# A change to a kernel

A Trainium2 kernel in Tile for eight cores. Each change is traced through the code before it is run; then its result is given, and at the end why.

## The inputs

From the reference program:

~~~python
kernel_name = 'mk_adaln_d1_jaxref_r4_e1c3d7'
~~~

The reference program's inputs, by name, type and shape, before any split over the cores:

~~~text
L0_attn_X: bfloat16 [4, 1024, 512]
L0_attn_Wq: bfloat16 [512, 512]
L0_attn_bq: bfloat16 [512]
L0_attn_Wk: bfloat16 [512, 512]
L0_attn_bk: bfloat16 [512]
L0_attn_Wv: bfloat16 [512, 512]
L0_attn_bv: bfloat16 [512]
L0_attn_Wo: bfloat16 [512, 512]
L0_attn_bo: bfloat16 [512]
L0_ffn_gate_w: bfloat16 [512, 64]
L0_ffn_bias: bfloat16 [64]
L0_ffn_w_gate: bfloat16 [64, 512, 192]
L0_ffn_w_up: bfloat16 [64, 512, 192]
L0_ffn_w_down: bfloat16 [64, 192, 512]
L0_ffn_ws_gate: bfloat16 [512, 192]
L0_ffn_ws_up: bfloat16 [512, 192]
L0_ffn_ws_down: bfloat16 [192, 512]
L0_c: bfloat16 [4, 512]
L0_wmod: bfloat16 [512, 3072]
~~~

## The kernel

This version passes the check below. Parts that the changes do not touch are left out, as marked.

~~~python
import numpy as np
import ml_dtypes
from concourse import mybir, bass
F32 = mybir.dt.float32
BF = mybir.dt.bfloat16
F16 = mybir.dt.float16
I32 = mybir.dt.int32
U32 = mybir.dt.uint32
ACT = mybir.ActivationFunctionType
OP = mybir.AluOpType
AX = mybir.AxisListType
GRP = [list(range(8))]
ALL8 = ("core_a", "core_b", "hbm")
def input_shard_spec():
    return {
        "L0_attn_X": (("core_a", "core_b"), None, None),
        "L0_attn_Wq": ("hbm", None),
        "L0_attn_Wk": ("hbm", None),
        "L0_attn_Wv": ("hbm", None),
        "L0_attn_bq": ("hbm",),
        "L0_attn_bk": ("hbm",),
        "L0_attn_bv": ("hbm",),
# ... lines 23 to 26 left out
    }
from concourse.libnrt import CoreAddress, get_dma_mask_from_physical, logical_to_physical_core_id
def exchange(tc, out, in_, rearrange=None, repeat=None):
    with tc.collective(replica_groups=GRP, shared_outs=[out], sems=1) as cc:
        (recv,) = cc.sems
        n = cc.remote_dma_broadcast_einops(out, in_, remote_sem=recv, rearrange=rearrange, repeat=repeat)
        cc.wait_inc(recv, n, acquire=[out])
def kernel(tc, ins, outs):
# ... lines 35 to 41 left out
    def const(pool, name, arr, dt, eng=None):
        npdt = {F32: np.float32, BF: bfnp, F16: np.float16}[dt]
        t = nc.inline_tensor(np.ascontiguousarray(arr.astype(npdt)), name="c_" + name)
        s = pool.tile(list(arr.shape), dt, name=name)
        (eng or nc.sync).dma_start(s[:], t[:])
        return s
    import contextlib
    import itertools
    with contextlib.ExitStack() as st:
        keep = st.enter_context(tc.sbuf_pool(name="keep", bufs=1))
        ps = st.enter_context(tc.psum_pool(name="ps", bufs=2))
        dram = st.enter_context(tc.tile_pool(name="dram", bufs=1, space=bass.MemoryType.DRAM))
        def psm():
            return ps.tile([128, 512], F32, name="sm", bufs=3)
        modb = keep.tile([128, 4, 2048], F32, name="modb")
        x_all = keep.tile([128, 8, 512], BF, name="x_all")
        WoT = keep.tile([128, 4, 512], BF, name="WoT")
        o_ab = keep.tile([128, 2, 8, 256], BF, name="o_ab")
# ... lines 60 to 67 left out
        mh = keep.tile([128, 8], F32, name="mh")
        nc.vector.memset(mh[:], -0.5)
        wz = p0.tile([128, 512], BF, name="wz")
        nc.vector.memset(wz[:], 0.0)
        dmy2 = p0.tile([128, 8], F32, name="dmy2")
        nc.scalar.activation(dmy2[:], mh[:], ACT.Exp)
        c_sb = p0.tile([4, 512], BF, name="c_sb")
        nc.sync.dma_start(c_sb[:], g["c"][:, :])
        qi = np.arange(128)
        NEG = -1e30
# ... lines 78 to 80 left out
        x_sb = p00.tile([128, 8, 512], BF, name="x_sb")
        xr = g["X"][0].rearrange("(t p) d -> p t d", p=128)
        nc.sync.dma_start(x_sb[:, 0:2], xr[:, 0:2])
        wm = p00.tile([128, 4, 384], BF, name="wm")
# ... lines 85 to 88 left out
        for nm in ("Wk", "Wq", "Wv"):
            w_sb[nm] = p00.tile([128, 2, 512], BF, name=nm + "s")
            nc.sync.dma_start(w_sb[nm][:], g[nm][:, :].rearrange("(o p) d -> p o d", p=128))
        bqk = p0.tile([128, 2, 2], BF, name="bqk")
# ... lines 93 to 95 left out
        if_ = keep.tile([128, 128], F32, name="if_")
        ih = keep.tile([128, 128], F16, name="ih")
        nc.gpsimd.tensor_copy(if_[:], ib)
        nc.gpsimd.tensor_copy(ih[:], ib)
        dmy = p0.tile([128, 8], F32, name="dmy")
        nc.gpsimd.memset(dmy[:], 1.0)
        nc.gpsimd.tensor_tensor(dmy[:], dmy[:], mh[:], OP.pow)
        warm = ps.tile([128, 512], F32, name="tr", bufs=1)
# ... lines 104 to 107 left out
        pt = ps.tile([128, 4, 4], BF, name="sm", bufs=3)
        for i in range(4):
            nc.tensor.transpose(pt[:, i, :], c_sb[:, i * 128:i * 128 + 128], ib[0:4, 0:4])
        cT = p0.tile([128, 16], F32, name="cT")
        nc.vector.tensor_copy(cT[:], pt[:].rearrange("p k b -> p (k b)"))
        e0 = p0.tile([128, 16], F32, name="e0")
        nc.scalar.activation(e0[:], cT[:], ACT.Exp, scale=-1.0)
# ... lines 115 to 117 left out
        sT = p0.tile([128, 2, 16], BF, name="sT")
# ... lines 119 to 125 left out
        mod_mine = p0.tile([128, 12], F32, name="mod_mine")
        nc.vector.tensor_copy(mod_mine[:], pm[:, 0:12])
        modT = p0.tile([128, 8, 12], F32, name="modT")
        exchange(tc, modT[:], mod_mine[:], repeat="R p f -> S p R f")
        mv = modT[:].rearrange("p r f -> p (r f)").rearrange("p (c b) -> p c b", b=4)
        sc1 = p0.tile([128, 8, 5], F32, name="sc1")
        nc.vector.memset(sc1[:], 0.0)
        nc.vector.tensor_copy(sc1[:, :, 0:4], mv[:, 0:8, :])
        scb = p0.tile([128, 8, 1], F32, name="scb")
        nc.vector.tensor_copy(scb[:], sc1[:, :, bass.ds(my_b, 1)])
        nc.vector.tensor_scalar(scb[:, 4:8, :], scb[:, 4:8, :], 1.0, None, op0=OP.add)
        sah = p0.tile([128, 4, 2], BF, name="sah")
        nc.vector.tensor_copy(sah[:, :, 0:1], scb[:, 0:4, :])
        nc.vector.tensor_tensor(sah[:, :, 1:2], scb[:, 0:4, :], sah[:, :, 0:1], OP.subtract)
        mf = keep.tile([128, 4, 4, 4], F32, name="mf")
        t0 = p0.tile([128, 4, 4], F32, name="t0")
# ... lines 142 to 149 left out
        pf = ps.tile([128, 512], F32, name="tr", bufs=1)
        nc.tensor.transpose(pf[0:64, 0:128], mf[:].rearrange("p s b k -> p (s b k)"), if_[:])
        mfT = p0.tile([64, 128], F32, name="mfT")
        nc.vector.tensor_copy(mfT[:], pf[0:64, 0:128])
        moddram = dram.tile([4, 4, 512], F32, name="moddram")
# ... lines 155 to 163 left out
        for nm in ("Wk", "Wq", "Wv"):
            wt = p0.tile([128, 4, 256], BF, name=nm + "T")
            pt = ps.tile([128, 4, 256], BF, name="sm", bufs=3)
            for k in range(4):
                for o in range(2):
                    nc.tensor.transpose(pt[:, k, o * 128:o * 128 + 128], w_sb[nm][:, o, k * 128:k * 128 + 128], ib)
            nc.scalar.copy(wt[:], pt[:])
            wT[nm] = wt
        st6 = p0.tile([128, 8, 6], F32, name="st6")
        mvr = p0.tile([128, 8, 2], F32, name="mvr")
        rstd = p0.tile([128, 8], F32, name="rstd")
        nmr = p0.tile([128, 8], F32, name="nmr")
        hhi = [p0.tile([128, 4, 512], F16, name=f"hhi{n}") for n in range(2)]
        hlo = [p0.tile([128, 4, 512], F16, name=f"hlo{n}") for n in range(2)]
        xn = [p00.tile([128, 512], F32, name="xn", bufs=8) for t in range(8)]
        for n in range(2):
            for t in range(4 * n, 4 * n + 4):
                nc.vector.bn_stats(st6[:, t, :], x_sb[:, t, :])
                nc.vector.bn_aggr(mvr[:, t, :], st6[:, t, :])
            ts = slice(4 * n, 4 * n + 4)
            nc.vector.tensor_scalar(rstd[:, ts], mvr[:, ts, 1], 1e-5, None, op0=OP.add)
            nc.gpsimd.tensor_tensor(rstd[:, ts], rstd[:, ts], mh[:, ts], OP.pow)
            nc.vector.scalar_tensor_tensor(nmr[:, ts], mvr[:, ts, 0], -1.0, rstd[:, ts], OP.mult, OP.mult)
            for t in range(4 * n, 4 * n + 4):
                if t % 2:
                    nc.vector.tensor_scalar(xn[t][:], x_sb[:, t, :], rstd[:, t:t + 1], nmr[:, t:t + 1], op0=OP.mult, op1=OP.add)
                else:
                    nc.scalar.activation(xn[t][:], x_sb[:, t, :], ACT.Identity, scale=rstd[:, t:t + 1], bias=nmr[:, t:t + 1])
            for k in range(4):
                if k % 2 == 0:
                    ptw = ps.tile([128, 2, 512], F32, name="big", bufs=2)
                pt = ptw[:, k % 2, :]
                for t in range(4):
                    nc.tensor.transpose(pt[:, t * 128:t * 128 + 128], xn[4 * n + t][:, k * 128:k * 128 + 128], if_[:])
                nc.scalar.activation(hhi[n][:, k, :], pt, ACT.Identity, scale=scb[:, 4 + k, :])
                nc.vector.scalar_tensor_tensor(hlo[n][:, k, :], pt, scb[:, 4 + k, :], hhi[n][:, k, :], OP.mult, OP.subtract)
        sc = float(32.0 ** -0.25)
        pb = psm()
        for qk, nm in ((0, "Wq"), (1, "Wk")):
            for o in range(2):
                for k in range(4):
                    nc.tensor.matmul(pb[:, (qk * 2 + o) * 2:(qk * 2 + o) * 2 + 2], wT[nm][:, k, o * 128:o * 128 + 128], sah[:, k, :], start=k == 0, stop=k == 3, skip_group_check=True)
        bqs = p0.tile([128, 2, 2], F32, name="bqs")
        nc.vector.tensor_reduce(bqs[:].rearrange("p a b -> p (a b)"), pb[:, 0:8].rearrange("p (a b) -> p a b", b=2), axis=AX.X, op=OP.add)
        nc.vector.tensor_tensor(bqs[:], bqs[:], bqk[:], OP.add)
        nc.vector.tensor_scalar(bqs[:], bqs[:], sc, None, op0=OP.mult)
        sar = p0.tile([128, 4, 2, 128], BF, name="sar")
        for k in range(4):
            nc.gpsimd.tensor_copy(sar[:, k], sah[:, k, :].unsqueeze(2).to_broadcast([128, 2, 128]))
        o_mine = [p1.tile([128, 8, 256], BF, name="o_mine")] * 2
        QS = [p1.tile([128, 4, 1024], F16, name=f"QS{o}") for o in range(2)]
        KS = [p1.tile([128, 4, 1024], F16, name=f"KS{o}") for o in range(2)]
        qn = [p0.tile([128, 1024], F16, name=f"qn{o}") for o in range(2)]
        kn = [p0.tile([128, 1024], F16, name=f"kn{o}") for o in range(2)]
        V = p1.tile([128, 8, 8, 65], F16, name="V")
        ql = [p0.tile([128, 1024], F16, name=f"ql{i}") for i in range(4)]
        one_d = nc.inline_tensor(np.concatenate([np.ones((1, 4096), np.float16), np.zeros((63, 4096), np.float16)]), name="c_one")
        def proj(o, qk, n):
            nm, nat = (("Wq", qn), ("Wk", kn))[qk]
            pq = psm()
            for i in range(8):
                src = hhi[n] if i < 4 else hlo[n]
                nc.tensor.matmul(pq[:], wT[nm][:, i % 4, o * 128:o * 128 + 128], src[:, i % 4, :], start=i == 0, stop=i == 7)
            sl_ = slice(n * 512, n * 512 + 512)
            nc.scalar.activation(nat[o][:, sl_], pq[:], ACT.Identity, scale=sc, bias=bqs[:, qk, o:o + 1])
            q32 = w2.tile([128, 512], F32, name="q32")
            nc.scalar.activation(q32[:], pq[:], ACT.Identity, scale=sc, bias=bqs[:, qk, o:o + 1])
            nc.gpsimd.tensor_tensor(ql[o * 2 + qk][:, sl_], q32[:], nat[o][:, sl_], OP.subtract)
        def stack(o, qk):
            S, nat = ((QS, qn), (KS, kn))[qk]
            lo = ql[o * 2 + qk]
            dh = dram.tile([128, 1024], F16, name=f"dh{o}{qk}")
            dl = dram.tile([128, 1024], F16, name=f"dl{o}{qk}")
            nc.sync.dma_start(dh[:], nat[o][:])
            nc.sync.dma_start(dl[:], lo[:])
            for j, src in enumerate((dh, dl, dh) if qk == 0 else (dh, dh, dl)):
                nc.sync.dma_start(S[o][j * 32:j * 32 + 32, :, :], src[:].rearrange("(h p) f -> p h f", h=4))
        proj(0, 1, 0)
        proj(0, 0, 0)
        nc.gpsimd.memset(V[:, :, :, 32:33], 1.0)
        s00.close()
        patx = contextlib.ExitStack()
        pa_ = patx.enter_context(tc.sbuf_pool(name="pat", bufs=2))
        CHB = [[(0, 512, 512)], [(1, 512, 512)], [(2, 512, 512)], [(3, 512, 512)], [(4, 512, 512)], [(5, 640, 384), (7, 896, 128)]]
        CHA = [[(0, 0, 512)], [(1, 128, 384), (3, 384, 128)], [(2, 256, 256), (6, 768, 256)]]
        ous = [pa_.tile([128, 8, 65], F32, name=f"ou{h}", bufs=1) for h in range(2)]
        for t in ous:
            nc.gpsimd.memset(t[:, 7, 33:65], 0.0)
        def row_max(p, order):
            o, pr = p // 2, p % 2
            for qh in order:
                full = o in stacked
                mx = pa_.tile([128, 2, 4, 2], F32, name=f"mxt{qh}")
                for i in range(4 * qh, 4 * qh + 4):
                    W = 128 * (i + 1)
                    for c0 in range(0, W, 512):
                        w = min(512, W - c0)
                        pp = ps.tile([128, 2, 512], F32, name="big", bufs=2)
                        for h in range(2):
                            r0 = 64 * pr + 32 * h
                            if full:
                                lhs, rhs = QS[o][:, 2 * pr + h, i * 128:i * 128 + 128], KS[o][:, 2 * pr + h, c0:c0 + w]
                            else:
                                lhs, rhs = qn[o][r0:r0 + 32, i * 128:i * 128 + 128], kn[o][r0:r0 + 32, c0:c0 + w]
                            nc.tensor.matmul(pp[:, h, 0:w], lhs, rhs, start=True, stop=True, skip_group_check=True)
                        if c0 + w == W:
                            for h in range(2):
                                nc.tensor.matmul(pp[:, h, w - 128:w], ib, mS, start=False, stop=True, skip_group_check=True)
                        nc.vector.tensor_reduce(mx[:, :, i % 4, c0 // 512], pp[:, :, 0:w], axis=AX.X, op=OP.max)
                        yield 0.07 + 2 * w / 960, mx[0:1, 0, i % 4, c0 // 512:c0 // 512 + 1]
                mneg = pa_.tile([128, 8], F32, name="mneg")
                if qh == 0:
                    nc.vector.tensor_scalar(mneg[:], mx[:].rearrange("p h i c -> p (h i) c")[:, :, 0], -1.0, None, op0=OP.mult)
                else:
                    nc.vector.tensor_reduce(mneg[:], mx[:].rearrange("p h i c -> p (h i) c"), axis=AX.X, op=OP.max, negate=True)
                pp = ps.tile([8, 128], F32, name="tr", bufs=1)
                nc.tensor.transpose(pp[0:8, 0:128], mneg[:], if_[:])
                mr = pa_.tile([8, 128], F16, name="mr")
                nc.scalar.copy(mr[:], pp[0:8, 0:128])
                maxed.add((p, qh))
                for h in range(2):
                    nc.scalar.dma_start(QS[o][96:97, 2 * pr + h, qh * 512:qh * 512 + 512], mr[4 * h:4 * h + 4, :])
        stacked = set()
        maxed = set()
        WAIT = object()
        PTs, loc = {}, {}
        def chunks(p, hh):
            o, pr = p // 2, p % 2
            hd = 2 * pr + hh
            PTs[p, hh] = PT = pa_.tile([128, 9, 512], F16, name="PT", bufs=3)
            for gi, grp in enumerate(CHB + CHA):
                while (p, 1 if gi < 6 else 0) not in maxed:
                    yield WAIT
                pp = psm()
                c0 = 0
                for j, q0, w in grp:
                    nc.tensor.matmul(pp[:, c0:c0 + w], KS[o][:, hd, j * 128:j * 128 + 128], QS[o][:, hd, q0:q0 + w],
                                     start=c0 == 0, stop=True, skip_group_check=True)
                    if q0 == j * 128:
                        nc.tensor.matmul(pp[:, c0:c0 + 128], ib, mT, start=False, stop=True, skip_group_check=True)
                    for q in range(q0, q0 + w, 128):
                        loc[(j, q // 128)] = (gi, c0 + q - q0)
                    c0 += w
                nc.scalar.activation(PT[:, gi, :], pp[:], ACT.Exp)
                yield 0.3
        def pv(p, hh):
            o, pr = p // 2, p % 2
            PT = PTs[p, hh]
            po = psm()
            for i in range(8):
                for j in range(i + 1):
                    gi, q0 = loc[(j, i)]
                    lhs, vv, c = PT[:, gi, q0:q0 + 128], V[:, j, p * 2 + hh, :], i * 65
                    if i < 7:
                        nc.tensor.matmul(po[:, c:c + 65], lhs, vv, start=j == 0, stop=j == i, skip_group_check=True)
                    else:
                        nc.tensor.matmul(po[:, c:c + 33], lhs, vv[:, 0:33], start=j == 0, stop=False, skip_group_check=True)
                        nc.tensor.matmul(po[:, c:c + 32], lhs, vv[:, 33:65], start=False, stop=j == i, skip_group_check=True)
                if i % 2:
                    yield (0.1, 0.2, 0.35, 0.55)[i // 2]
            eng = nc.vector if p == 3 or (p, hh) == (1, 1) else nc.gpsimd
            ou = ous[hh]
            nc.scalar.copy(ou[:].rearrange("p i d -> p (i d)")[:, 0:488], po[:, 0:488])
            rc = pa_.tile([128, 8, 1], F32, name="rc")
            nc.vector.reciprocal(rc[:], ou[:, :, 32:33])
            os_ = pa_.tile([128, 8, 32], F32, name="os_")
            nc.vector.tensor_tensor(os_[:], ou[:, :, 0:32], ou[:, :, 33:65], OP.add)
            c0 = pr * 64 + hh * 32
            nc.vector.tensor_tensor(o_mine[o][:, :, c0:c0 + 32], os_[:], rc[:].to_broadcast([128, 8, 32]), OP.mult)
            o32 = pa_.tile([128, 8, 32], F32, name="o32", bufs=1)
            eng.tensor_tensor(o32[:], os_[:], rc[:].to_broadcast([128, 8, 32]), OP.mult)
            eng.tensor_tensor(o_mine[o][:, :, 128 + c0:160 + c0], o32[:], o_mine[o][:, :, c0:c0 + 32], OP.subtract)
        def step(p, hh, prev):
            m, q = chunks(p, hh), pv(*prev) if prev else iter(())
            for i, v in enumerate(m):
                yield v
                if v is not WAIT and i >= 1:
                    w = next(q, None)
                    if w is not None:
                        yield w
            yield from q
        loads = []
        def gated(src):
            if loads:
                dst, el, dr = loads.pop(0)
                nc.gpsimd.tensor_copy(el, src)
                nc.gpsimd.dma_start(dst, dr)
        steps = [0]
        def weave(main, fill, alpha):
            budget = 0.0
            for d, src in main:
                steps[0] += 1
                if steps[0] > 26:
                    gated(src)
                budget += d * alpha
                while budget > 0.0:
                    c = next(fill, None)
                    if c is None:
                        return
                    if c is WAIT:
                        budget = min(budget, 0.0)
                        break
                    budget -= c
        def vproj():
            pbv = psm()
            for i in range(8):
                nc.tensor.matmul(pbv[:, 0:256], sar[:, i % 4, i // 4, :], wT["Wv"][:, i % 4, :], start=i == 0, stop=i == 7)
            bv2 = p0.tile([128, 256], F32, name="bv2")
            nc.vector.tensor_tensor(bv2[:], pbv[:, 0:256], bv_b[:], OP.add)
            yield 1.0
            for t in range(8):
                pv = psm()
                for i in range(8):
                    src = hhi[t // 4] if i < 4 else hlo[t // 4]
                    nc.tensor.matmul(pv[:, 0:256], src[:, i % 4, (t % 4) * 128:(t % 4) * 128 + 128], wT["Wv"][:, i % 4, :], start=i == 0, stop=i == 7)
                v32 = w2.tile([128, 256], F32, name="v32")
                vh = v32[:].rearrange("p (h d) -> p h d", h=8)
                nc.vector.tensor_tensor(v32[:], pv[:, 0:256], bv2[:], OP.add)
                nc.scalar.copy(V[:, t, :, 0:32], vh)
                nc.gpsimd.tensor_tensor(V[:, t, :, 33:65], vh, V[:, t, :, 0:32], OP.subtract)
                yield 0.53
        def fill0():
            proj(0, 1, 1)
            yield 0.1
            proj(0, 0, 1)
            yield 3.6
            stack(0, 1)
            stack(0, 0)
            stacked.add(0)
            yield from vproj()
            for n in range(2):
                for qk in (1, 0):
                    proj(1, qk, n)
                    yield 2.1
            stack(1, 1)
            stack(1, 0)
            stacked.add(1)
        def maxes():
            for p in range(4):
                yield from row_max(p, (0, 1) if p == 0 else (1, 0))
        for o in range(2):
            nc.sync.dma_start(KS[o][96:128, :, :], one_d[0:32, :])
            nc.sync.dma_start(QS[o][96:128, :, :], one_d[32:64, :])
        bv_b = p0.tile([128, 256], BF, name="bv_b")
        nc.sync.dma_start(bv_b[:], g["bv"][:].unsqueeze(0).to_broadcast([128, 256]))
        main = maxes()
        weave(main, fill0(), 0.8)
        s0.close()
        pw = st.enter_context(tc.sbuf_pool(name="pw", bufs=1, side="right"))
        wg = pw.tile([128, 8, 4, 192], BF, name="wg")
        wu = pw.tile([128, 8, 4, 192], BF, name="wu")
        wd = pw.tile([96, 8, 2, 512], BF, name="wd")
        sg = pw.tile([128, 4, 192], BF, name="sg")
        su = pw.tile([128, 4, 192], BF, name="su")
        sd = pw.tile([96, 2, 512], BF, name="sd")
# ... lines 419 to 433 left out
        dm_e = pad((ae_e[:, None] == np.tile(ar(8), 8)[None, :]) * 1.0)
        dm_a = pad((ae_a[:, None] == np.repeat(ar(12), 8)[None, :]) * 1.0)
        cf = const(pw, "cf", np.concatenate([np.tile(rst.reshape(1, 256), (128, 1)),
                                             np.tile(kbase.reshape(1, 64), (128, 1)), dm_e, dm_a], axis=1), F32)
# ... lines 438 to 444 left out
        gw = keep.tile([128, 4, 64], BF, name="gw")
        bo_b = keep.tile([128, 512], BF, name="bo_b")
        eb_b = keep.tile([128, 64], BF, name="eb_b")
# ... lines 448 to 451 left out
        gwf = keep.tile([128, 4, 64], F32, name="gwf")
        nc.gpsimd.tensor_copy(gwf[:], gw[:])
        ones32 = pat2.tile([128, 128], F32, name="ones32")
        nc.gpsimd.memset(ones32[:], 1.0)
        gp = pat2.tile([128, 4, 4, 64], F32, name="gp")
        gs = pat2.tile([128, 512], F32, name="gs")
        Gh = pw.tile([128, 4, 4, 64], F16, name="Gh")
        Gl = pw.tile([128, 4, 4, 64], F16, name="Gl")
        lgc = pw.tile([128, 2, 4, 64], F32, name="lgc")
        def prep_gp():
            for i, sec in ((1, 1), (0, 2)):
                for b in range(4):
                    nc.gpsimd.tensor_tensor(gp[:, :, b], gwf[:], mf[:, sec, b, :].unsqueeze(2).to_broadcast([128, 4, 64]), OP.mult)
                gk = gp[:].rearrange("p k b e -> p k (b e)")
                if i == 0:
                    nc.gpsimd.tensor_copy(Gh[:], gp[:])
                    nc.gpsimd.tensor_tensor(Gl[:], gp[:], Gh[:], OP.subtract)
                nc.gpsimd.tensor_tensor(gk[:, 0:2], gk[:, 0:2], gk[:, 2:4], OP.add)
                nc.gpsimd.tensor_tensor(gs[:, i * 256:i * 256 + 256], gk[:, 0], gk[:, 1], OP.add)
                yield 0.1
        def prep_router():
            pc = ps.tile([128, 512], F32, name="tr", bufs=1)
            nc.tensor.matmul(pc[:], ones32[:], gs[:], start=True, stop=True)
            nc.vector.tensor_copy(lgc[:].rearrange("p i b e -> p (i b e)"), pc[:])
            yield 1.0
        def zipped(main, side, skip, rate):
            acc = 0.0
            for i, v in enumerate(main):
                yield v
                acc += rate if i >= skip else 0.0
                if acc >= 1.0:
                    acc -= 1.0
                    w = next(side, None)
                    if w is not None:
                        yield w
            yield from side
        nc.sync.dma_start(bo_b[:], g["bo"][:].unsqueeze(0).to_broadcast([128, 512]))
        nc.sync.dma_start(eb_b[:], g["bias"][:].unsqueeze(0).to_broadcast([128, 64]))
        xg = pw.tile([128, 4, 512], F32, name="xg")
        pas = []
        oTs = {}
        def wo_t(b, tag):
            pt = ps.tile([128, 4, 128], BF, name=tag, bufs={"tr": 1, "sm": 3}[tag])
            for k in range(4):
                nc.tensor.transpose(pt[:, k, :], o_all[0][:, 2 * b + k % 2, (k // 2) * 128:(k // 2) * 128 + 128], ib)
            oTs[b] = pw.tile([128, 4, 128], BF, name="oTa", bufs=3)
            nc.scalar.copy(oTs[b][:], pt[:])
        def wo_m(b):
            if b % 2 == 0:
                pas.append(ps.tile([128, 2, 512], F32, name="big", bufs=2))
            for k in range(4):
                nc.tensor.matmul(pas[b // 2][:, b % 2, :], oTs[b][:, k, :], WoT[:, 2 * (k % 2), :], start=k == 0, stop=False, skip_group_check=True)
                if k % 2:
                    yield 0.5
        def half_wo():
            for b in range(3):
                wo_t(b, "sm")
            yield from wo_m(0)
            wo_t(3, "sm")
            for b in range(1, 4):
                yield from wo_m(b)
        def prep_wot():
            for kk in range(2):
                pt = ps.tile([128, 2, 512], BF, name="sm", bufs=3)
                for k in range(2):
                    for o in range(4):
                        nc.tensor.transpose(pt[:, k, o * 128:o * 128 + 128], wo_sb[:, o, (kk * 2 + k) * 128:(kk * 2 + k) * 128 + 128], ib)
                nc.vector.tensor_copy(WoT[:, kk * 2:kk * 2 + 2, :], pt[:])
                yield 0.6
        def prep_xg():
            for b in range(4):
                nc.vector.tensor_tensor(xg[:, b, :], bo_b[:], modb[:, b, 0:512], OP.mult)
                nc.vector.tensor_tensor(xg[:, b, :], xg[:, b, :], x_all[:, 2 * b, :], OP.add)
                yield 0.1
        def fill1():
            prev = None
            for p in range(2):
                for hh in range(2):
                    yield from step(p, hh, prev)
                    prev = (p, hh)
            yield from step(2, 0, prev)
            exchange(tc, o_all[0], o_mine[0][:], rearrange="R p S f -> S p R f")
            yield from zipped(step(2, 1, (2, 0)), itertools.chain(prep_wot(), prep_gp(), prep_xg()), 1, 0.6)
            order = tc.manual_schedule(engines={mybir.EngineType.PE, mybir.EngineType.DVE, mybir.EngineType.Activation})
            order.__enter__()
            yield from zipped(itertools.chain(step(3, 0, (2, 1)), step(3, 1, (3, 0)), pv(3, 1)), prep_router(), 16, 1.0)
            exchange(tc, o_all[1], o_mine[1][:], rearrange="R p S f -> S p R f")
            yield from half_wo()
            order.__exit__(None, None, None)
        fill = fill1()
        weave(main, fill, 0.8)
        while loads:
            dst, el, dr = loads.pop(0)
            nc.gpsimd.dma_start(dst, dr)
        for _ in fill:
            pass
        patx.close()
        s1.close()
        p2 = st.enter_context(tc.sbuf_pool(name="ph2", bufs=1, reuse_waits="tile"))
        v2 = st.enter_context(tc.sbuf_pool(name="v2", bufs=2, reuse_waits="tile"))
        Gts = [p2.tile([128, 6, 512], BF, name=f"Gt{i}") for i in range(3)]
        dmy3 = p2.tile([128, 8], F32, name="dmy3")
        nc.scalar.activation(dmy3[:], mh[:], ACT.Sigmoid)
        x1 = xg
        h2T = p2.tile([128, 4, 4, 128], F16, name="h2T")
        sum1 = p2.tile([128, 4], F32, name="sum1")
        ssq = p2.tile([128, 4], F32, name="ssq")
        nmn = p2.tile([128, 4], F32, name="nmn")
        rs2 = p2.tile([128, 4], F32, name="rs2")
        nm2 = p2.tile([128, 4], F32, name="nm2")
        h2d = dram.tile([4, 8, 128, 512], F16, name="h2d")
        cum = p2.tile([128, 256], F32, name="cum")
        lgp = ps.tile([128, 256], F32, name="tr", bufs=1)
        A = {}
        lgf = sb_ = p2.tile([128, 4, 64], F32, name="sb_")
        bas = tmp = p2.tile([128, 4, 64], F32, name="tmp")
        def s1(b):
            pt = ps.tile([128, 4, 128], BF, name="sm", bufs=3)
            for k in range(4):
                nc.tensor.transpose(pt[:, k, :], o_all[1][:, 2 * b + k % 2, (k // 2) * 128:(k // 2) * 128 + 128], ib)
            A["oT", b] = oT = v2.tile([128, 4, 128], BF, name="oT")
            (nc.vector.tensor_copy if b % 2 else nc.scalar.copy)(oT[:], pt[:])
        def sM(b):
            A["pa", b] = pa = pas[b // 2][:, b % 2, :]
            for k in range(4):
                nc.tensor.matmul(pa, A["oT", b][:, k, :], WoT[:, 2 * (k % 2) + 1, :], start=False, stop=k == 3, skip_group_check=True)
        def sA(b):
            A["xn", b] = t1 = v2.tile([128, 512], F32, name="x2n", bufs=4)
            nc.vector.tensor_tensor(t1[:], A["pa", b], modb[:, b, 0:512], OP.mult)
            c = slice(b, b + 1)
            nc.vector.scalar_tensor_tensor(x1[:, b, :], t1[:], 1.0, xg[:, b, :], OP.mult, OP.add, accum_out=sum1[:, c])
            nc.vector.tensor_scalar(nmn[:, c], sum1[:, c], -1.0 / 512.0, None, op0=OP.mult)
            nc.scalar.activation(t1[:], x1[:, b, :], ACT.Square, bias=nmn[:, c], accum_out=ssq[:, c])
        def sB(b):
            c = slice(b, b + 1)
            nc.vector.tensor_scalar(rs2[:, c], ssq[:, c], 1.0 / 512.0, 1e-5, op0=OP.mult, op1=OP.add)
            nc.gpsimd.tensor_tensor(rs2[:, c], rs2[:, c], mh[:, c], OP.pow)
            nc.gpsimd.tensor_tensor(nm2[:, c], nmn[:, c], rs2[:, c], OP.mult)
        def sT(b):
            A["pt", b] = pt = ps.tile([128, 512], F32, name="sm", bufs=3)
            for k in range(4):
                nc.tensor.transpose(pt[:, k * 128:k * 128 + 128], x1[:, b, k * 128:k * 128 + 128], if_[:])
            A["hi", b] = hi = v2.tile([128, 512], F16, name="xb", bufs=4)
            nc.scalar.copy(hi[:], pt[:])
        def sL(b):
            A["lo", b] = lo = v2.tile([128, 512], F16, name="xb", bufs=4)
            nc.vector.tensor_tensor(lo[:], A["pt", b][:], A["hi", b][:], OP.subtract)
        def sG(b, part):
            for k in range(4):
                w = A[part, b][:, k * 128:k * 128 + 128]
                for q, G in enumerate((Gh, Gl) if part == "hi" else (Gh,)):
                    nc.tensor.matmul(lgp[:, b * 64:b * 64 + 64], w, G[:, k, b, :], start=part == "hi" and k == 0 and q == 0, stop=part == "lo" and k == 3, skip_group_check=True)
        def sX(b):
            nc.scalar.activation(A["xn", b][:], x1[:, b, :], ACT.Identity, scale=rs2[:, b:b + 1], bias=nm2[:, b:b + 1])
        def sF(b):
            nc.vector.scalar_tensor_tensor(bas[:, b, :], lgc[:, 0, b, :], nm2[:, b:b + 1], lgc[:, 1, b, :], OP.mult, OP.add)
            nc.vector.scalar_tensor_tensor(lgf[:, b, :], lgp[:, b * 64:b * 64 + 64], rs2[:, b:b + 1], bas[:, b, :], OP.mult, OP.add)
        def sm(b):
            hm = A["xn", b]
            nc.gpsimd.tensor_tensor(hm[:], hm[:], modb[:, b, 1024:1536], OP.mult)
        def sh(b):
            A["h2", b] = h2 = v2.tile([128, 512], F16, name="h2", bufs=4)
            nc.gpsimd.tensor_tensor(h2[:], A["xn", b][:], modb[:, b, 512:1024], OP.add)
        def s5(b):
            share(b, h2d[b], A["h2", b][:], repeat="R p f -> S R p f")
        def share(i, dst, src, **kw):
            n = cc.remote_dma_broadcast_einops(dst, src, remote_sem=cc.sems[i], **kw)
            cc.wait_inc(cc.sems[i], n, acquire=[dst])
        sa_ = p2.tile([96, 2, 512], BF, name="sa_")
        pgs = {}
        def h2_t(b):
            pt = ps.tile([128, 4, 128], F16, name="sm", bufs=3)
            for k in range(4):
                nc.tensor.transpose(pt[:, k, :], A["h2", b][:, k * 128:k * 128 + 128], ih[:])
            nc.scalar.copy(h2T[:, :, b, :], pt[:])
        def shared(f, u, half):
            if f not in pgs:
                pgs[f] = ps.tile([128, 1024], F32, name="big", bufs=2)
            w, c = (sg, su)[u], u * 512 + half * 256
            for k in range(4):
                nc.tensor.matmul(pgs[f][0:96, c:c + 256], w[:, k, f * 96:f * 96 + 96], h2T[:, k, 2 * half:2 * half + 2].rearrange("p b t -> p (b t)"),
                                 start=k == 0, stop=k == 3, skip_group_check=True)
        sgm = p2.tile([128, 4, 64], F32, name="sgm")
        selR = p2.tile([128, 8, 8, 4], BF, name="selR")
        codeR = p2.tile([128, 8, 8, 4], F32, name="codeR")
        Yd = dram.tile([8, 8, 96, 512], BF, name="Yd")
        selv_r, code_r = selR[:].rearrange("p c e b -> p c (e b)"), codeR[:].rearrange("p c e b -> p c (e b)")
        second = contextlib.ExitStack()
        cc = second.enter_context(tc.collective(replica_groups=GRP, shared_outs=[h2d[b] for b in range(4)] + [selv_r, code_r] + [Yd[q] for q in range(8)], sems=14))
        order = tc.manual_schedule(engines={mybir.EngineType.PE, mybir.EngineType.DVE, mybir.EngineType.Activation, mybir.EngineType.Pool})
        order.__enter__()
        s1(0)
        s1(1)
        s1(2)
        sM(0)
        sM(1)
        s1(3)
        sM(2)
        sA(0)
        sT(0)
        sM(3)
        sA(1)
        sB(0)
        sT(1)
        sG(0, "hi")
        sL(0)
        sX(0)
        sA(2)
        sB(1)
        sG(0, "lo")
        sT(2)
        sG(1, "hi")
        sL(1)
        sm(0)
        sX(1)
        sA(3)
        sB(2)
        sG(1, "lo")
        sT(3)
        sG(2, "hi")
        sL(2)
        sh(0)
        s5(0)
        sF(0)
        sB(3)
        sG(2, "lo")
        sG(3, "hi")
        sL(3)
        sG(3, "lo")
        sm(1)
        sh(1)
        s5(1)
        sF(1)
        sF(2)
        sX(2)
        sF(3)
        nc.scalar.activation(sgm[:], lgf[:], ACT.Sigmoid)
        sX(3)
        sm(2)
        sh(2)
        nc.vector.tensor_tensor(sb_[:], sgm[:], eb_b[:].unsqueeze(1).to_broadcast([128, 4, 64]), OP.add)
        gsv = sb_[:].rearrange("p b (g e) -> p (b g) e", e=8)
        H = p2.tile([128, 32, 4], F32, name="hi4")
        L = p2.tile([128, 32, 4], F32, name="lo4")
        nc.vector.tensor_tensor(H[:], gsv[:, :, 0:4], gsv[:, :, 4:8], OP.max)
        nc.vector.tensor_tensor(L[:], gsv[:, :, 0:4], gsv[:, :, 4:8], OP.min)
        n = 4
        while n > 1:
            n //= 2
            H2 = p2.tile([128, 32, n], F32, name=f"H{n}")
            L2 = p2.tile([128, 32, n], F32, name=f"L{n}")
            M2 = p2.tile([128, 32, n], F32, name=f"M{n}")
            nc.vector.tensor_tensor(M2[:], H[:, :, 0:n], H[:, :, n:2 * n], OP.min)
            nc.vector.tensor_tensor(L2[:], L[:, :, 0:n], L[:, :, n:2 * n], OP.max)
            nc.vector.tensor_tensor(H2[:], H[:, :, 0:n], H[:, :, n:2 * n], OP.max)
            nc.vector.tensor_tensor(L2[:], L2[:], M2[:], OP.max)
            H, L = H2, L2
        gsc = p2.tile([128, 4, 8], F32, name="gsc")
        nc.vector.tensor_tensor(gsc[:], H[:].rearrange("p (b g) o -> p b (g o)", b=4), L[:].rearrange("p (b g) o -> p b (g o)", b=4), OP.add)
        g8 = p2.tile([128, 4, 8], F32, name="g8")
        pen = p2.tile([128, 4, 8], F32, name="pen")
        for b in range(4):
            nc.vector.max(g8[:, b, :], gsc[:, b, :])
        nc.vector.tensor_tensor(pen[:], gsc[:], g8[:, :, 3:4].to_broadcast([128, 4, 8]), OP.is_lt)
        nc.vector.scalar_tensor_tensor(tmp[:].rearrange("p b (g e) -> p (b g) e", e=8), pen[:].rearrange("p b g -> p (b g)").unsqueeze(2).to_broadcast([128, 32, 8]),
                                       -1e30, gsv, OP.mult, OP.add)
        t8 = p2.tile([128, 4, 8], F32, name="t8")
        for b in range(4):
            nc.vector.max(t8[:, b, :], tmp[:, b, :])
        selS = p2.tile([128, 8, 8, 4], BF, name="selS")
        selv = selS[:].rearrange("p g e b -> p b g e")
        for b in range(4):
            nc.vector.tensor_scalar(selv[:, b], tmp[:, b, :].rearrange("p (g e) -> p g e", e=8), t8[:, b, 5:6], None, op0=OP.is_ge)
        h2_t(0)
# ... lines 726 to 735 left out
        smm = p2.tile([128, 4], F32, name="smm")
# ... lines 737 to 745 left out
        pp = ps.tile([128, 2, 256], F32, name="tr", bufs=1)
# ... lines 747 to 754 left out
        pos = p2.tile([128, 256], F32, name="pos")
        nc.vector.tensor_tensor(pos[:].rearrange("p (t e) -> p t e", e=8), cum[:].rearrange("p (e t) -> p t e", e=8), pp[:, 0, 0:256].rearrange("p (t e) -> p t e", e=8), OP.add)
        val = p2.tile([128, 256], F32, name="val")
        nc.vector.scalar_tensor_tensor(v_s(val[:]), v_s(pos[:]), 96.0, ms_, OP.is_lt, OP.mult)
        pv1 = p2.tile([128, 256], F32, name="pv1")
        nc.vector.scalar_tensor_tensor(pv1[:], pos[:], 1.0, val[:], OP.add, OP.mult)
        code = p2.tile([128, 8, 8, 4], F32, name="code")
        nc.scalar.copy(code[:].rearrange("p c e b -> p b (c e)"), v_s(pv1[:]))
        share(5, code_r, code[:].rearrange("p c e b -> p c (e b)"), rearrange="R p S f -> S p R f")
        posi = p2.tile([128, 256], I32, name="posi")
        nc.vector.tensor_scalar(posi[:], pv1[:], -1.0, None, op0=OP.add)
        bmi = p2.tile([128, 256], I32, name="bmi")
        nc.vector.tensor_scalar(bmi[:], posi[:], 7, None, op0=OP.bitwise_and)
        bh = p2.tile([128, 256], F16, name="bh")
        nc.vector.tensor_copy(bh[:], bmi[:])
        ah = p2.tile([128, 256], F16, name="ah")
        nc.vector.tensor_tensor(ah[:], posi[:], bmi[:], OP.subtract)
        oA = p2.tile([128, 32, 12, 8], BF, name="oA")
        Ys = [oA[:].rearrange("p t a e -> p (t a e)")[0:96, i * 512:i * 512 + 512] for i in range(6)] + [p2.tile([96, 512], BF, name=f"Y{i}")[:] for i in (6, 7)]
        oB = p2.tile([128, 32, 8, 8], F16, name="oB")
# ... lines 775 to 779 left out
        for f in range(2):
            ss = v2.tile([128, 512], F32, name="x2n", bufs=4)[0:96, :]
# ... lines 782 to 787 left out
        pr = p2.tile([96, 8, 8], F32, name="pr")
        nc.vector.tensor_tensor(pr[:].rearrange("p j e -> p (j e)"), px[0:96, 0:64], dme, OP.mult)
        slot = p2.tile([96, 8], F32, name="slot")
        nc.vector.tensor_reduce(slot[:], pr[:], axis=AX.X, op=OP.add)
        D = p2.tile([96, 12, 8], F16, name="D")
# ... lines 793 to 795 left out
        idx = p2.tile([96, 8], U32, name="idx")
# ... lines 797 to 800 left out
        B = {}
        def g0(e):
            if e < 4:
                B["xb", e] = xb = v2.tile([128, 512], F16, name="xb", bufs=4)[0:96, :]
            else:
                B["xb", e] = xb = oB[:].rearrange("p t j e -> p (t j e)")[0:96, (e - 4) * 512:(e - 3) * 512]
            nc.gpsimd.indirect_dma_start(out=xb, out_offset=None, in_=h2rows, in_offset=bass.IndirectOffsetOnAxis(ap=idx[:, e:e + 1], axis=0), compute_op=OP.bypass)
        def g0t(e):
            xb = B["xb", e]
            pt = ps.tile([128, 4, 128], F16, name="tr", bufs=1)
            for k in range(4):
                nc.tensor.transpose(pt[:, k, 0:96], xb.rearrange("s (p k) -> s k p", k=4)[:, k, :], ih[0:96, 0:96])
            XT = v2.tile([128, 4, 96], F16, name="XT")
            nc.vector.tensor_copy(XT[:], pt[:, :, 0:96])
            B["XT", e] = XT
        def g1(e):
            XT = B["XT", e]
            B["pg", e] = pg = ps.tile([96, 4, 96], F32, name="big", bufs=2)
            for f in range(4):
                w = wg if f < 2 else wu
                for k in range(4):
                    nc.tensor.matmul(pg[:, f, :], w[:, e, k, (f % 2) * 96:(f % 2) * 96 + 96], XT[:, k, :], start=k == 0, stop=k == 3, skip_group_check=True)
        def g2(e):
            pg = B["pg", e]
            sl = v2.tile([96, 2, 96], F32, name="sl")
            nc.scalar.activation(sl[:], pg[:, 0:2, :], ACT.Sigmoid)
            nc.vector.tensor_tensor(sl[:], sl[:], pg[:, 0:2, :], OP.mult)
            ae = v2.tile([96, 2, 96], BF, name="ae")
# ... lines 829 to 832 left out
            Y = Ys[e]
            nc.scalar.copy(Y, py[0:96, :])
            B["n", e] = cc.remote_dma_broadcast_einops(Yd[e], Y, remote_sem=cc.sems[6 + e], repeat="R p f -> S R p f")
        order = tc.manual_schedule(engines={mybir.EngineType.Pool})
# ... lines 837 to 863 left out
        k8 = p2.tile([128, 4, 8], F32, name="k8")
        for b in range(4):
            nc.vector.max(k8[:, b, :], kk_[:, b, :])
        has = p2.tile([128, 32], BF, name="has")
# ... lines 868 to 870 left out
        fl = p2.tile([1, 32], I32, name="fl")
        nc.vector.tensor_copy(fl[:], pn[0:1, 0:32])
        kidx = p2.tile([128, 4, 8], U32, name="kidx")
        k8c = p2.tile([128, 4, 8], F32, name="k8c")
# ... lines 875 to 878 left out
        eq_ = v2.tile([128, 512], F32, name="x2n", bufs=4)
        eq = eq_[:, 0:384].rearrange("p (k m) -> p k m", k=6)
        wk = p2.tile([128, 4, 6], F32, name="wk")
# ... lines 882 to 893 left out
        C = {}
        def c1(b):
            C["dg", b] = dg = v2.tile([128, 6, 128], BF, name="dg", bufs=3)
            for k in range(6):
                nc.scalar.activation(dg[:, k, :], ib, ACT.Copy, scale=wk[:, b, k:k + 1])
            C["Gt", b] = Gts[(3 - b) % 3]
        def c1g(b, groups):
            Gt = C["Gt", b]
            def fetch(*ks):
                for k in ks:
                    nc.gpsimd.indirect_dma_start(out=Gt[:, k, :], out_offset=None, in_=Yrows, in_offset=bass.IndirectOffsetOnAxis(ap=kidx[:, b, k:k + 1], axis=0), compute_op=OP.bypass)
            for ks in groups:
                with tc.If(flags[b, ks[0]] > 0):
                    fetch(*ks)
        def c2(b):
# ... lines 909 to 914 left out
            t2 = v2.tile([128, 512], F32, name="x2n", bufs=4)
            nc.vector.tensor_tensor(t2[:], po[:], modb[:, b, 1536:2048], OP.mult)
            om = v2.tile([128, 512], BF, name="om", bufs=4)
            nc.vector.tensor_tensor(om[:], t2[:], x1[:, b, :], OP.add)
            C["om", b] = om
            for arm in tc.SwitchCoreId([mybir.EngineType.Pool]):
                r = arm.logical % 8
                to0 = lambda q: logical_to_physical_core_id(arm.logical - r, arm.node_id_4) if q < 0 else get_dma_mask_from_physical(
                    logical_to_physical_core_id(arm.logical - r + q, arm.node_id_4), to0(-1))
                dst = CoreAddress.from_physical(to0(-1))
                if r:
                    cc.remote_dma(oalls[b][:, r, :], om[:], remote_sem=cc.sems[b], pid=dst.pnc, routing_id=dst.rid, dma_engine_mask=to0(r))
                else:
                    if b == 3:
                        cc.wait_entry_barrier(synchronizes=oalls)
                    cc.wait_inc(cc.sems[b], sum(to0(q).bit_count() for q in range(1, 8)), acquire=[oalls[b]])
        def c3(b):
            ob = out[b].rearrange("(r p) f -> p r f", p=128)
            with tc.If(sp_pid == 0):
                nc.sync.dma_start(ob[:, 0], C["om", b][:])
                for r in (slice(1, 5), slice(5, 8)):
                    nc.sync.dma_start(ob[:, r], oalls[b][:, r])
# ... lines 937 to 957 left out
~~~

## The check

Each version is built for the chip and then run in the instruction-level simulator with its race detector on. The run must end, and the outputs must be finite and agree with the reference within bounds. A version can fail by a data race, a semaphore race, a deadlock, NaN or inf, wrong values, a read of memory that it has not written, or a refusal by the build. The simulator fills memory that was never written with NaN and refuses most reads of bytes that still belong to an earlier tile. Tile gives a tile its slot at its first write; tiles of one tag take their slots in the order in which the code first writes them, while other ready work may be reordered; a deadlock over slots is found when the kernel is built. The race detector takes semaphore waits and drains, with what follows from them, as order. Queue order serves between TensorE's matmuls and transposes, except in the row-tile case below; on another engine it does not order a compute instruction's write after an earlier compute instruction's read, whatever the distance. It also counts as data races, when nothing orders them, two engines on one PSUM bank and 32-partition quadrant, reads included; two matmuls from different row tiles of one tiling mode into one bank and quadrant; and two Pool instructions in which different Q7 cores both read or both write the same 16 partitions, the cores being counted from each operand's start partition. A wait on an engine's compute instruction covers its earlier compute instructions. Most reads of SBUF or PSUM bytes last written under another tensor's name are refused, padding included.

## Change 1, to the kernel above

~~~diff
--- before.py
+++ after.py
@@ -245,7 +245,7 @@
         patx = contextlib.ExitStack()
         pa_ = patx.enter_context(tc.sbuf_pool(name="pat", bufs=2))
         CHB = [[(0, 512, 512)], [(1, 512, 512)], [(2, 512, 512)], [(3, 512, 512)], [(4, 512, 512)], [(5, 640, 384), (7, 896, 128)]]
-        CHA = [[(0, 0, 512)], [(1, 128, 384), (3, 384, 128)], [(2, 256, 256), (6, 768, 256)]]
+        CHA = [[(2, 256, 256), (6, 768, 256)], [(0, 0, 512)], [(1, 128, 384), (3, 384, 128)]]
         ous = [pa_.tile([128, 8, 65], F32, name=f"ou{h}", bufs=1) for h in range(2)]
         for t in ous:
             nc.gpsimd.memset(t[:, 7, 33:65], 0.0)
@@ -310,7 +310,7 @@
             o, pr = p // 2, p % 2
             PT = PTs[p, hh]
             po = psm()
-            for i in range(8):
+            for i in (4, 5, 6, 7, 0, 1, 2, 3):
                 for j in range(i + 1):
                     gi, q0 = loc[(j, i)]
                     lhs, vv, c = PT[:, gi, q0:q0 + 128], V[:, j, p * 2 + hh, :], i * 65
@@ -335,9 +335,12 @@
             eng.tensor_tensor(o_mine[o][:, :, 128 + c0:160 + c0], o32[:], o_mine[o][:, :, c0:c0 + 32], OP.subtract)
         def step(p, hh, prev):
             m, q = chunks(p, hh), pv(*prev) if prev else iter(())
+            last = (p, hh) == (3, 1)
+            if last:
+                q = itertools.chain(q, pv(p, hh))
             for i, v in enumerate(m):
                 yield v
-                if v is not WAIT and i >= 1:
+                if v is not WAIT and i >= 1 and not (last and i > 6):
                     w = next(q, None)
                     if w is not None:
                         yield w
@@ -534,7 +537,7 @@
             yield from zipped(step(2, 1, (2, 0)), itertools.chain(prep_wot(), prep_gp(), prep_xg()), 1, 0.6)
             order = tc.manual_schedule(engines={mybir.EngineType.PE, mybir.EngineType.DVE, mybir.EngineType.Activation})
             order.__enter__()
-            yield from zipped(itertools.chain(step(3, 0, (2, 1)), step(3, 1, (3, 0)), pv(3, 1)), prep_router(), 16, 1.0)
+            yield from zipped(itertools.chain(step(3, 0, (2, 1)), step(3, 1, (3, 0))), prep_router(), 16, 1.0)
             exchange(tc, o_all[1], o_mine[1][:], rearrange="R p S f -> S p R f")
             yield from half_wo()
             order.__exit__(None, None, None)
@@ -570,7 +573,7 @@
             for k in range(4):
                 nc.tensor.transpose(pt[:, k, :], o_all[1][:, 2 * b + k % 2, (k // 2) * 128:(k // 2) * 128 + 128], ib)
             A["oT", b] = oT = v2.tile([128, 4, 128], BF, name="oT")
-            (nc.vector.tensor_copy if b % 2 else nc.scalar.copy)(oT[:], pt[:])
+            (nc.vector.tensor_copy if b == 1 else nc.scalar.copy)(oT[:], pt[:])
         def sM(b):
             A["pa", b] = pa = pas[b // 2][:, b % 2, :]
             for k in range(4):
@@ -642,16 +645,16 @@
         order.__enter__()
         s1(0)
         s1(1)
+        sM(0)
         s1(2)
-        sM(0)
         sM(1)
         s1(3)
+        sA(0)
         sM(2)
-        sA(0)
         sT(0)
-        sM(3)
         sA(1)
         sB(0)
+        sM(3)
         sT(1)
         sG(0, "hi")
         sL(0)
~~~

### Trace

1. The diff, hunk by hunk.
 - `CHA`: the group `[(2,256,256),(6,768,256)]` moves from gi 8 to gi 6; `(0,0,512)` becomes gi 7 and `[(1,..),(3,..)]` gi 8. Touches `PT[:, gi]` and `loc`.
 - `pv`: `i` runs 4,5,6,7,0,1,2,3. Touches columns `i*65` of the PSUM tile `po` (tag `sm`) and the yielded costs.
 - `step`: for (3,1), `q` becomes pv(3,0) chained to pv(3,1), and pulls stop after `i > 6`.
 - `fill1`: the trailing `pv(3, 1)` is dropped.
 - `s1`: the copy for b = 3 goes from VectorE to ScalarE (tag `oT`, two buffers).
 - Schedule: `sM`, `s1` and `sA` calls are permuted, touching `pas` banks, `oT` slots and `sm` slots.

2. CHA contents. gi 6 now holds keys 2 at columns 0..255 (queries 256..511) and keys 6 at 256..511 (queries 768..1023). `loc[(j, q // 128)] = (gi, c0 + q - q0)` is computed from the same loop, so loc[(6,6)] = (6,256), loc[(6,7)] = (6,384), loc[(2,2)] = (6,0), and (0,0..3) sits in gi 7. `start=c0 == 0` clears the bank's bits once; the second matmul, with start False, finds bits clear on columns 256..511 and overwrites, which is the accumulate rule the Trainium skill's page "PSUM — Partial Sum Buffer" states. Masks go on at `q0 == j * 128`: 256 = 2·128 and 768 = 6·128, both then accumulate on set bits. All three CHA groups still have gi ≥ 6, so `1 if gi < 6 else 0` still gates them on the (p, 0) maximum, and gi 6's queries 768.. use the (p, 1) maximum already gated for gi 0. Every head uses one table, so `loc` does not change between heads.

3. Does the new `i` order break accumulation in `po`? Each i runs all its j without a yield between them: for i = 4, j = 0 has start True at columns 260..324, then j = 1..4 add. i = 5 with j = 0 clears bits of the whole bank, but group 4 is complete, and only bits are cleared, not data. i = 7: j = 0 writes 455..487 with start; `po[:, c:c + 32]` adds the low part on set bits, through j = 7. Next, i = 0 starts at columns 0..64 and clears bits again; columns 455..487 keep their data. The last trip, i = 3, writes 195..259. Columns 0..487 are all written before `nc.scalar.copy(ou..., po[:, 0:488])`. Column 487 never gets a stop, but `skip_group_check=True` stands on these matmuls and stop has no effect on the data.

4. Yields in `pv`: `if i % 2` fires at i = 5, 7, 1, 3, with costs 0.35, 0.55, 0.1, 0.2. There are four yields, the same sum, and indices within the tuple. `weave` merely shifts interleaving slightly; correctness of a shifted interleaving rests on the gates `maxed` and `stacked`, which are tested in emission order.

5. Last step, with real pulls. Would pv(3,1) read a `PT` group not yet emitted? `m` = chunks(3,1) yields after each group's Exp. Pulls happen at enumerate i = 1..6:
 - i = 1..4 (gi 1..4 emitted): pv(3,0) yields its i = 5, 7, 1, 3.
 - i = 5 (gi 0..5 emitted): pv(3,0) runs its tail and ends; the chain enters pv(3,1), which takes `PTs[3, 1]`, set when chunks started, and does i = 4 (keys 0..4, gi 0..4) and i = 5 (keys 0..5, gi 0..5). All are emitted.
 - i = 6 (gi 6 emitted): pv(3,1) does i = 6 and 7; keys 6 are in gi 6 and key 7 in gi 5. Both are emitted.
 - i = 7, 8: `not (last and i > 6)` stops pulls. `yield from q` then does i = 0..3 from gi 6, 7, 8.
 The CHA reorder is what makes the sixth pull legal; under the old order keys 6 would have been in gi 8.

6. The count in step 5 assumes no WAIT. With one WAIT at i = 0, chunk gi 5 would arrive at i = 6, and the sixth pull would read gi 6 too early. Can `chunks(3,1)` yield WAIT? It waits for (3,1) and (3,0) in `maxed`. `step(3, 0, (2, 1))` finishes first in the chain, and its own nine groups needed both entries; `maxed` only grows. So no WAIT can occur in the last step, and i equals gi throughout. In step(3,0), WAITs may raise i, but `last` is False there and its pv is of (2,1), whose PT is complete.

7. Slots of `sm` (three buffers) in the last step, in manual order on PE, DVE and Activation. gi 0, gi 1 and po(3,0) hold three; gi 2..5 reuse the two buffers that Exps release, since pv(3,0) keeps its bank. At the fifth pull the `ou` copy of pv(3,0) is emitted before po(3,1)'s first matmul, so po(3,1) can take a released slot; gi 6..8 then rotate through the other two. PE at po(3,1) i = 5 waits on Exp of gi 5, which waits on PE work already issued; Activation then does Exp gi 5, the `ou[0]` copy (waiting on pv(3,0) matmuls issued earlier on PE), Exp gi 6. No instruction waits on a later one. `ous[0]` and `ous[1]` are different tiles; `rc` and `os_` have two buffers and `o32` one, with DVE using it in order. `PT` has three buffers and (2,1) was finished in step(3,0).

8. Dropping the trailing `pv(3, 1)`: is its tail still ahead of `exchange(tc, o_all[1], o_mine[1][:], ...)`? `yield from q` exhausts the chain, tail included, before `zipped` ends, so all writes of `o_mine[1]` precede the send. `prep_router` is still pulled at the seventeenth main yield (later by nothing: 13 yields in step(3,0), then 9 + 6 + 2 in the last step), and `yield from side` drains it otherwise. `gs` was finished when the earlier `zipped` drained `prep_gp`.

9. `s1(3)` on ScalarE: PSUM read, SBUF bf16 write, legal. For `oT` with two buffers: copy 0 takes one, copy 1 the other, copy 2 needs sM(0) done, copy 3 needs sM(1) done. PE order is now t0 t1 M0 t2 M1 t3 M2 T0 M3 T1; each M stands before the copy that reuses its slot. Activation order is copy 0, copy 2, copy 3, then Square of sA(0). M2 waits on copy 2 and M3 on copy 3, both ahead of anything that needs M2 or M3. No cycle.

10. Permuted sA/sM. sA(0) reads `pas[0][:, 0]` after M0; sA(1) reads `pas[0][:, 1]` after M1, emitted earlier; sA(2) and sA(3) come after M2 and M3. T0 on PE waits for DVE's `x1[:, 0]`, whose DVE chain waits only on copy 1's PE work, M0 and older data. Each half of `pas[i]` is a full 2 KiB bank, so M1 or M3 does not write the bank sA(0) or sA(2) reads, and Tile's semaphores order any same-bank pair of two engines within one tile, as sM and sA in `pas[i]`. `sm` use: t0..t3 are freed by their copies, then pt(0) and pt(1) live until sL(0) and sL(1), both emitted before a fourth is needed: sT(2) follows sL(0).

11. Weighing. No certain fault was found. The riskiest new access is pv(3,1)'s read of `PT[:, 6]` at the sixth pull; it closes by `for gi, grp in enumerate(CHB + CHA)` with keys 6 now in gi 6, and by the absence of WAIT after step(3,0). The remaining doubt is the slot allocation under shifted interleaving, where the omitted lines show nothing against it. The forecast is that the version passes.

Verdict before the run: it passes the check (chance of passing: 90 in 100).

### Result

The version passed the check.

## Why change 1 passed

A near version read memory that it had not written, or went out of bounds:

~~~text
concourse.bass_interp.WorkerFailure: Worker process crashed during simulation: 1 (exit code 1), 3 (exit code 1), 4 (exit code 1), 7 (exit code 1)
Worker 1 raised RuntimeError: Attempt to read data for sbuf tensor PT_1763 (id: 159) accessed memory that's potentially conflicting with
- PT_1412 (line 293, id: 145)
(The other workers' errors a
~~~

From that version to this one:

~~~diff
--- before.py
+++ after.py
@@ -246,5 +246,5 @@
         pa_ = patx.enter_context(tc.sbuf_pool(name="pat", bufs=2))
         CHB = [[(0, 512, 512)], [(1, 512, 512)], [(2, 512, 512)], [(3, 512, 512)], [(4, 512, 512)], [(5, 640, 384), (7, 896, 128)]]
-        CHA = [[(0, 0, 512)], [(1, 128, 384), (3, 384, 128)], [(2, 256, 256), (6, 768, 256)]]
+        CHA = [[(2, 256, 256), (6, 768, 256)], [(0, 0, 512)], [(1, 128, 384), (3, 384, 128)]]
         ous = [pa_.tile([128, 8, 65], F32, name=f"ou{h}", bufs=1) for h in range(2)]
         for t in ous:
~~~

The likeliest break was the early start of `pv(3, 1)`, chained behind `pv(3,0)` while `chunks(3,1)` is still writing `PT`. With no WAIT, pull i follows group gi = i. `pv(3,0)` uses four pulls. The fifth does queries 4 and 5, which need gi 0..5; the sixth does queries 6 and 7, which also need keys 6. The new `CHA` puts `[(2, 256, 256), (6, 768, 256)]` first, so loc[(6,6)] = (6,256) and loc[(6,7)] = (6,384), and gi 6 has just been emitted. `not (last and i > 6)` stops pulls, and queries 0..3, which need gi 6..8, run only after all nine groups.

The near version differs only in `CHA`: keys 6 lay in gi 8, so the sixth pull read `PT[:, 8]` before its Exp was written. The message names a read of `PT_1763` in bytes potentially conflicting with `PT_1412`. The tag has `bufs=3`, so `PT_1763` is likely head (3,1), and `PT_1412` likely (2,0), three heads earlier; the message names neither head nor group.

The deciding rule, from the stated check and this message: most reads of bytes that still belong to an earlier tile are refused, a matmul's read of `PT` among them. The code decides which group that is.

On a chip. No chip run of this version is shown, and a pass in the simulator leaves that open.

The trace in hindsight. Step 5 decided it: the pull-by-pull count put keys 6 in gi 6 at the sixth pull and said the old order would have put them in gi 8, which is the near version's fault. Step 6 closed its one assumption, no WAIT in the last step, from `maxed` and the finished step(3,0). The pass settles step 11's remaining doubt about slot allocation, for the build and the simulator. Step 11 had let left-out lines stand as showing nothing against it, which was a guess.

To carry over. When a consumer generator is pulled while its producer is still emitting groups, tabulate for each pull which groups have been written and which the consumer reads, counting wait yields and the index at which pulling stops.
